# A change to a kernel

A Trainium2 kernel in raw Bass. Each change is traced through the code before it is run; then its result is given, and at the end why.

## The inputs

From the reference program:

~~~python
kernel_name = 'mk_adaln_d1_jaxref_r4_f4c4b8'
_drawn_inputs = setup_inputs
def setup_inputs(seed: int=0):
    np.random.seed(seed)
    _w = jnp.asarray
    def _L0_attn_setup():
        import jax, jax.numpy as jnp
        import numpy as np
        B, N, D_IN, D_OUT, H = (2, 512, 256, 256, 16)
        HEAD_DIM = D_OUT // H
        key = jax.random.key(seed)
        ks = jax.random.split(key, 8)
        s = 0.02
        return {'x': jax.random.normal(ks[0], (B, N, D_IN), dtype=jnp.float32), 'Wq': jax.random.normal(ks[1], (D_IN, D_OUT), dtype=jnp.float32) * s, 'Wk': jax.random.normal(ks[2], (D_IN, D_OUT), dtype=jnp.float32) * s, 'Wv': jax.random.normal(ks[3], (D_IN, D_OUT), dtype=jnp.float32) * s, 'Wo': jax.random.normal(ks[4], (D_OUT, D_OUT), dtype=jnp.float32) * s, 'bo': jnp.zeros((D_OUT,), dtype=jnp.float32), 'w': jax.random.uniform(ks[5], (H,), dtype=jnp.float32), 'v': jax.random.uniform(ks[6], (H,), dtype=jnp.float32)}
    _L0_attn_in = _L0_attn_setup()
    def _L0_ffn_setup():
        import jax, jax.numpy as jnp
        import numpy as np
        B, S, D = (4, 1024, 256)
        DD = 4 * D
        N_EXPERTS = 8
        CAPACITY = 1.0
        LN_EPS = 1e-05
        key = jax.random.key(seed)
        ks = jax.random.split(key, 8)
        s1 = 1.0 / np.sqrt(D)
        s2 = 1.0 / np.sqrt(DD)
        return {'x': jax.random.normal(ks[0], (B, S, D), jnp.float32), 'gate_w': jax.random.normal(ks[1], (N_EXPERTS, D), jnp.float32) * 0.02, 'ln_w': jnp.ones((D,), jnp.float32), 'ln_b': jnp.zeros((D,), jnp.float32), 'fc1s': jax.random.normal(ks[2], (N_EXPERTS, DD, D), jnp.float32) * s1, 'b1s': jax.random.normal(ks[3], (N_EXPERTS, DD), jnp.float32) * s1, 'fc2s': jax.random.normal(ks[4], (N_EXPERTS, D, DD), jnp.float32) * s2, 'b2s': jax.random.normal(ks[5], (N_EXPERTS, D), jnp.float32) * s2}
    _L0_ffn_in = _L0_ffn_setup()
    _L0_c = _w((lambda *s: np.random.randn(*s).astype(np.float32) * 0.05)(2, 256))
    _L0_wmod = _w((lambda *s: np.random.randn(*s).astype(np.float32) * 0.05)(256, 6 * 256) * 256 ** (-0.5))
    _d = {'L0_attn_x': _L0_attn_in['x'], 'L0_attn_Wq': _L0_attn_in['Wq'], 'L0_attn_Wk': _L0_attn_in['Wk'], 'L0_attn_Wv': _L0_attn_in['Wv'], 'L0_attn_Wo': _L0_attn_in['Wo'], 'L0_attn_bo': _L0_attn_in['bo'], 'L0_attn_w': _L0_attn_in['w'], 'L0_attn_v': _L0_attn_in['v'], 'L0_ffn_gate_w': _L0_ffn_in['gate_w'], 'L0_ffn_ln_w': _L0_ffn_in['ln_w'], 'L0_ffn_ln_b': _L0_ffn_in['ln_b'], 'L0_ffn_fc1s': _L0_ffn_in['fc1s'], 'L0_ffn_b1s': _L0_ffn_in['b1s'], 'L0_ffn_fc2s': _L0_ffn_in['fc2s'], 'L0_ffn_b2s': _L0_ffn_in['b2s'], 'L0_c': _L0_c, 'L0_wmod': _L0_wmod}
    _x0 = _d['L0_attn_x']
    _d['L0_attn_x'] = jax.random.normal(jax.random.fold_in(jax.random.key(seed), 1), (2, 2048, 256), dtype=_x0.dtype)
    del _x0
    return _d
def setup_inputs(seed=0):
    import zlib
    import numpy as np
    out = dict(_drawn_inputs(seed))
    spreads = {'L0_attn_bo': (0.0, 0.322), 'L0_ffn_ln_w': (1.0, 0.6), 'L0_ffn_ln_b': (0.0, 2.0)}
    factors = {'L0_attn_Wq': 8.0,
     'L0_attn_Wk': 8.0,
     'L0_attn_Wv': 8.0,
     'L0_attn_Wo': 8.0,
     'L0_attn_w': 8.0,
     'L0_attn_v': 8.0,
     'L0_ffn_b1s': 49.429,
     'L0_ffn_b2s': 64.0}
    for name, (base, spread) in spreads.items():
        noise = np.random.default_rng([zlib.crc32(name.encode()), seed]).standard_normal(out[name].shape)
        drawn = base * np.exp(spread * noise) if base else spread * noise
        out[name] = jnp.asarray(drawn.astype(out[name].dtype))
    for name, factor in factors.items():
        out[name] = (out[name] * factor).astype(out[name].dtype)
    return out
~~~

## The kernel

This version passes the check below. Parts that the changes do not touch are left out, as marked.

~~~python
from contextlib import ExitStack
import concourse.bass as bass
from concourse import mybir
F32 = mybir.dt.float32
BF16 = mybir.dt.bfloat16
I32 = mybir.dt.int32
U32 = mybir.dt.uint32
ALU = mybir.AluOpType
ACT = mybir.ActivationFunctionType
AX = mybir.AxisListType
P = 128
B, N, D = 2, 2048, 256
H = 16
HD = D // H
TOK = B * N
NT = TOK // P
BT = N // P
KC = D // P
E = 8
F = 4 * D
FC = F // P
CAP = TOK // E
# ... lines 23 to 25 left out
LN_GROUP = 4
NG = NT // LN_GROUP
GW = LN_GROUP * P
# ... lines 29 to 31 left out
VW = 32
# ... lines 33 to 35 left out
def adaln_block(nc, x, c_t, wmod, wq, wk, wv, wo, bo, dist_w, dist_v, gate_t, ln_w, ln_b,
                fc1_t, b1, fc2_t, b2, consts, out):
    ctx = ExitStack()
    with ctx:
        def sb(name, shape, dt=F32):
            return ctx.enter_context(nc.sbuf_tensor(name, shape, dt))
        def ps(name, shape, dt=F32):
            return ctx.enter_context(nc.psum_tensor(name, shape, dt))
        def dram(name, shape, dt):
            return nc.dram_tensor(name, shape, dt, kind="Internal").ap()
        q_split = dram("q_split", (3, D, TOK), BF16)
# ... lines 47 to 52 stand in the diff
        region_c = sb("region_c", [P, NT * D])
        region_s = sb("region_s", [P, 4096])
        region_t = sb("region_t", [P, 4096])
        region_o = sb("region_o", [P, 4096])
# ... lines 57 to 63 stand in the diff
        mask_full = bconst[:, C_FULL:C_FULL + P]
        same_expert = bconst[:, C_SAME:C_SAME + P]
        rows_before = bconst[:, C_BELOW:C_BELOW + P]
        tile_of = bconst[:, C_TILE:C_TILE + NT * E]
# ... lines 68 to 75 left out
        b1_sb = sb("b1_sb", [P, E, FC])
        moments = sb("moments", [P, NT, 2])
        rstd = sb("rstd", [P, NT])
        stacks = region_s[:, :].bitcast(BF16).rearrange("p (b w t) -> p b w t", b=B, w=2)
# ... lines 80 to 85 stand in the diff
                src = q_split[s, bass.ds(h * HD, HD), t0:t0 + N]
                src = bass.AP(tensor=src.tensor, offset=src.offset, ap=[[0, copies], *src.ap])
                sp.dma_start(stacks[first * HD:(first + copies) * HD, b, 0, :], src).then_inc(loaded[b], 16)
            for first, count in ((0, 3), (3, 3), (6, 2)):
                src = k_split[0:count, bass.ds(h * HD, HD), t0:t0 + N]
                sp.dma_start(stacks[first * HD:(first + count) * HD, b, 1, :], src).then_inc(loaded[b], 16)
            src = factor_rows[bass.ds(h, 1), 0:N]
            sp.dma_start(factors[:, b, :], bass.AP(tensor=src.tensor, offset=src.offset, ap=[[1, P], [1, N]])).then_inc(loaded[b], 16)
        with ExitStack() as st, nc.Block() as block:
            sem = lambda name: st.enter_context(nc.semaphore(name))
            ld_x = [sem(f"ld_x{i}") for i in range(4)]
# ... lines 97 to 107 left out
            PB, SPLITS = 3, 4
            psum_xt = st.enter_context(nc.psum_tensor("psum_xt", [P, KC, GW], F32))
            psum_proj = st.enter_context(nc.psum_tensor("psum_proj", [P, PB, GW], F32))
# ... lines 111 to 129 left out
            stats = st.enter_context(nc.sbuf_tensor("stats", [P, NT, 6], F32))
            gtmp = region_p[:, 1536:2048].rearrange("p (i d) -> p i d", i=2)
            XQ = NT // 4
            N_REST = 6
            @block.sync
            def _(sp):
# ... lines 136 to 143 left out
                for u in range(4 * NG):
# ... lines 145 to 155 left out
                    dst = (q_split, k_split)[which]
# ... lines 157 to 161 left out
            def _(pool):
# ... lines 163 to 206 left out
                def deviation(i):
                    act.wait_ge(var_done, i + 1)
                    nc.scalar.activation(rstd[:, i * XQ:(i + 1) * XQ], rstd[:, i * XQ:(i + 1) * XQ],
                                         ACT.Sqrt).then_inc(sqrt_done, 1)
# ... lines 211 to 245 left out
            def _(dve):
# ... lines 247 to 307 left out
                def gate_rows(n):
# ... lines 309 to 318 left out
                    dst = gates[:, b, 2, :] if i else attn_gate[:, b, :]
# ... lines 320 to 352 left out
            def _(pe):
# ... lines 354 to 384 left out
                for g in range(NG):
# ... lines 386 to 406 left out
                    if 1 <= g < 1 + 2 * B:
                        mod_rows(g - 1)
        attention(nc, locals())
# ... lines 410 to 416 stand in the diff
    ROUNDS = 17
    GROUPS = 2 * B
    NR = ROUNDS * GROUPS
    BATCHES = (4, 4, 4, 5)
    NBT = GROUPS * len(BATCHES)
# ... lines 422 to 428 stand in the diff
    for region, counts in packing:
        starts = [sum(counts[:m]) * P for m in range(len(counts))]
        rows.update({nb - 1: region[:, at:at + nb * P] for nb, at in zip(counts, starts)})
    sums = region_o[:, 3584:4096].rearrange("p (i w t) -> p i w t", i=2, w=2)
    weight_slots = [region_p[:, i * SW:(i + 1) * SW] for i in range(4)] + [region_o[:, i * SW:(i + 1) * SW] for i in range(5)]
    firsts = ((12, 13, 14, 15), (8, 9, 10, 11))
    seconds = ((3, 2, 1, 0), (7, 6, 5, 4))
# ... lines 436 to 442 left out
        count = -(-nb // (SW // P))
# ... lines 444 to 450 left out
    NS = len(slots)
    slots_of = [[s for s in range(NS) if slots[s][0] == n] for n in range(NTL)]
    first_of = [min(s for s in range(NS) if tiles[slots[s][0]][0] == b) for b in range(B)]
    last_of = [max(s for s in range(NS) if tiles[slots[s][0]][0] == b) for b in range(B)]
    before = [sum(hi - lo for _, lo, hi in slots[:s]) for s in range(NS)]
    due = [at / STREAMS - LEAD for at in before]
    ready = [max(due[s] + (slots[s][2] - slots[s][1]) / STREAMS for s in slots_of[n]) for n in range(NTL)]
    def block_of(r, j):
        long, short = firsts[r // ROUNDS % 2][j], seconds[r // ROUNDS % 2][j]
# ... lines 460 to 465 left out
    for g in range(GROUPS):
        for m, size in enumerate(BATCHES):
            batch_of += [g * len(BATCHES) + m] * size
            batch_end.append(len(batch_of) - 1)
# ... lines 470 to 492 stand in the diff
    events += [(ready[n] + 1.0, "negate", n) for n in pools]
    events += [(ready[n] + 1.01, "prelu", n) for n in prelus]
    events += [(ready[n] + 1.3, "pshift", n) for n in pools]
    events += [(ready[n] + (2.4 if n in pools else 1.2), "mask", n) for n in range(NTL)]
    events.sort()
    order_of_all = sorted((t + h * NR, what, j, h) for h in range(H) for t, what, j in events)
    mask_order = [n for _, what, n in events if what == "mask"]
    masked_to = [mask_order.index(n) + 1 for n in range(NTL)]
    for kind in ("shift", "relu", "negate", "prelu", "pshift"):
        order = [n for _, what, n in events if what == kind]
# ... lines 503 to 508 left out
    with ExitStack() as st, nc.Block() as block:
        sem = lambda name: st.enter_context(nc.semaphore(name))
        score_done, scaled = sem("score_done"), sem("scaled")
# ... lines 512 to 557 stand in the diff
                    b, t = tiles[n]
                    if j == first_of[b]:
                        pe.wait_ge(loaded[b], h * LOADS + LOADS)
                    pe.wait_ge(scaled, h * NS + (FREE_SCALED + j - SB + 1))
                    nc.tensor.matmul(score_ps[:, j % SB, 0:(hi - lo) * P], stacks[:, b, 0, t * P:(t + 1) * P],
                                     stacks[:, b, 1, lo * P:hi * P], start=True, stop=True).then_inc(score_done, 1)
                elif what == "turn":
# ... lines 565 to 576 stand in the diff
                    g = j // len(BATCHES)
                    b = g // 2
                    if j % len(BATCHES) == 0:
                        pe.wait_ge(pv_saved, h * GROUPS + (FREE_SAVED + g))
                        if g % 2 == 0:
                            pe.wait_ge(values_done[b], h + 1)
                    pe.wait_ge(exp_done, h * NR + (FREE_EXP + batch_end[j] + 1))
                    for r in range(NR):
                        if batch_of[r] == j:
                            for q in range(STREAMS):
                                t, k, short = block_of(r, q)
# ... lines 588 to 599 stand in the diff
            act.sem_inc(exp_done, FREE_EXP)
            act.sem_inc(pv_saved, FREE_SAVED)
            def emit(what, j, h):
                if what == "values":
                    act.wait_ge(pv_done, h * NBT + (FREE_PV - NBT + NBT // B * (j + 1)))
                    nc.scalar.copy(vblock[:, j, :, 0:HD], vals[:, j * BT:(j + 1) * BT, bass.ds(h * HD, HD)]).then_inc(values_done[j], 1)
                elif what == "turn":
# ... lines 607 to 613 stand in the diff
                    lo, hi = m * nb // 2, (m + 1) * nb // 2
                    act.wait_ge(scaled, h * NS + (FREE_SCALED + max(s for s in slots_of[n] if slots[s][1] < hi) + 1))
                    row = rows[tiles[n][1]][:, lo * P:hi * P]
# ... lines 617 to 629 stand in the diff
                    b, t = tiles[n]
                    if j == first_of[b]:
# ... lines 632 to 639 left out
                    nc.vector.tensor_tensor_reduce(out=rows[t][:, lo * P:hi * P], in0=score_ps[:, j % SB, 0:(hi - lo) * P],
                                                   in1=factors[:, b, u0:u0 + (hi - lo) * P], scale=1.0,
                                                   scalar=maxima[:, place - 1, n:n + 1] if place else 0.0, op0=ALU.mult, op1=ALU.max,
                                                   accum_out=maxima[:, place, n:n + 1]).then_inc(scaled, 1)
                elif what == "shift":
# ... lines 645 to 666 stand in the diff
                if what == "negate":
                    wait_top(pool, n, h)
                    nc.gpsimd.tensor_scalar(maxima[:, 4, n:n + 1], top(n), -1.0, 0.0, ALU.mult, ALU.add).then_inc(negated, 1)
                elif what == "prelu":
                    row = rows[tiles[n][1]]
                    nc.gpsimd.tensor_scalar(row, row, LARGEST, 0.0, ALU.min, ALU.max).then_inc(relu_pool, 1)
                elif what == "pshift":
                    if n in prelus:
                        pool.wait_ge(relu_pool, h * len(prelus) + (prelus.index(n) + 1))
                    else:
                        pool.wait_ge(relu_act, h * (2 * len(relus)) + 2 * (relus.index(n) + 1))
                    pool.wait_ge(negated, h * len(pools) + (pools.index(n) + 1))
                    row = rows[tiles[n][1]]
                    nc.gpsimd.tensor_scalar(row, row, maxima[:, 4, n:n + 1], 1.0, ALU.add, ALU.mult).then_inc(shifted_pool, 1)
                elif what == "mask":
                    if n in dshifts:
                        pool.wait_ge(shifted, h * len(dshifts) + (dshifts.index(n) + 1))
                    else:
                        pool.wait_ge(shifted_pool, h * len(pools) + (pools.index(n) + 1))
                    t = tiles[n][1]
                    diagonal = rows[t][:, t * P:(t + 1) * P]
                    nc.gpsimd.affine_select(out=diagonal, in_=diagonal, pattern=[[-1, P]], compare_op=ALU.is_ge, fill=MASKED,
                                            base=P - 1, channel_multiplier=-1).then_inc(masked, 1)
            over_heads(emit)
def mixture(nc, o):
    g_ = lambda *names: [o[k] for k in names]
    x, out, normed, fc1_t, fc2_t, b2 = g_("x", "out", "normed", "fc1_t", "fc2_t", "b2")
# ... lines 694 to 699 stand in the diff
    G = NT // GT
    GB = G // B
    COLS = NT * E
    LOW = 32
    HIGH = CAP // LOW
    DIGITS = 15
# ... lines 706 to 713 stand in the diff
        gbh_done, base_done, normed_done = sem("gbh_done"), sem("base_done"), sem("normed_done")
        st_out, st_normed, st_scores = sem("st_out"), sem("st_normed"), sem("st_scores")
        dve_step, cleared = sem("dve_step2"), sem("cleared2")
        centred, exped, scores_done, scores_turned = sem("centred"), sem("exped"), sem("scores_done"), sem("scores_turned")
        counted, totalled, places_done, places_turned = sem("counted"), sem("totalled"), sem("places_done"), sem("places_turned")
        onehot_done, tokens_mm, tokens_done, idx_moved = sem("onehot_done"), sem("tokens_mm"), sem("tokens_done"), sem("idx_moved")
        ld_weights, gathered = [sem("ld_weights0"), sem("ld_weights1")], [sem("gathered0"), sem("gathered1")]
        idx_copied, y_turned, yt_done = sem("idx_copied"), sem("y_turned"), sem("yt_done")
        fc1_mm, gelu_done, fc2_mm, o_done, scattered = sem("fc1_mm"), sem("gelu_done"), sem("fc2_mm"), sem("o_done"), sem("scattered")
        sum_done, kept_done, gw_step, bits_set = sem("sum_done"), sem("kept_done"), sem("gw_step"), sem("bits_set")
        var_done, sqrt_done = [sem("var1_done"), sem("var2_done")], [sem("sqrt1_done"), sem("sqrt2_done")]
# ... lines 725 to 745 stand in the diff
        found = st.enter_context(nc.sbuf_tensor("found", [P, 2 + 2 * TRIES], I32))
        threshold, digit_found = found[:, 0:1], found[:, 1:2]
        candidates, next_ones = found[:, 2:2 + TRIES], found[:, 2 + TRIES:2 + 2 * TRIES]
# ... lines 749 to 763 stand in the diff
        sides = st.enter_context(nc.sbuf_tensor("sides", [P, B, E, EC], F32))
        kept = st.enter_context(nc.sbuf_tensor("kept", [P, 2, B, EC], F32))
# ... lines 766 to 776 left out
        def over_experts(eng, emit):
# ... lines 778 to 780 left out
            emit(E - 2, E // 2 - 1, 0, True, False)
            emit(E - 1, E // 2 - 1, 1, False, False)
        def at(e, base=0):
# ... lines 784 to 793 stand in the diff
                sp.dma_start(out[t0 * P:t1 * P, :].rearrange("(t p) d -> p t d", p=P), base[:, t0:t1, :]).then_inc(st_out, 16)
                sp.wait_ge(normed_done, g + 1)
                sp.dma_start(normed[t0 * P:t1 * P, 0:D].rearrange("(t p) d -> p t d", p=P), nrm[:, t0:t1, :]).then_inc(st_normed, 16)
            def load(e, i):
                src = fc1_t[at(e), :, :]
                sp.dma_start(w1_sb[i], src.rearrange("o (k p) f -> p (o k) f", p=P)).then_inc(ld_weights[i], 16)
                src = fc2_t[at(e), :, :]
                sp.dma_start(w2_sb[i], src.rearrange("o (f p) d -> p (o f) d", p=P)).then_inc(ld_weights[i], 16)
                src = b2[at(e), :]
# ... lines 803 to 812 left out
            with sp.Fori(0, E // 2 - 1) as i:
                for j in range(2):
                    sp.wait_ge(sum_done, i * (2 * EC) + (2 + (j + 1) * EC))
                    load(2 * i + (2 + j), j)
# ... lines 817 to 844 stand in the diff
                            pe.wait_ge(h2t_done, KC * (g - 1) + k + 1)
# ... lines 846 to 853 stand in the diff
                    else:
                        pe.wait_ge(cleared, 1)
                    for k in range(KC):
                        for i in range(GT):
# ... lines 858 to 865 stand in the diff
                    nc.tensor.transpose(small_ps[:, 0:P], gate_t_sb[:, g % 2, :], ident[:, :]).then_inc(gate_back, 1)
# ... lines 867 to 890 left out
            def turn(n, i):
# ... lines 892 to 896 left out
            def emit(e, n, i, ahead, gathers):
                pe.wait_ge(ld_weights[i], n * 48 + 48)
                pe.wait_ge(yt_done, e * KC + KC)
                for f in range(FC):
                    pe.wait_ge(gelu_done, e * FC + (f + 1))
                    for k in range(KC):
                        last = nc.tensor.matmul(fc1_ps[f % 2][:, :], w1_sb[i][:, k, f * P:(f + 1) * P], yt[:, i, k, :],
                                                start=(k == 0), stop=(k == KC - 1))
                    last.then_inc(fc1_mm, 1)
                if ahead:
                    turn(n + i, 1 - i)
                for c in range(EC):
                    pe.wait_ge(sum_done, e * EC + (c + 1))
                    for f in range(FC):
                        if c == 0 and f >= FC - 2:
                            pe.wait_ge(gelu_done, e * FC + (f + 3))
                        last = nc.tensor.matmul(fc2_ps[c % 2][:, 0:D], hidden[:, f, c * P:(c + 1) * P], w2_sb[i][:, f, :],
                                                start=(f == 0), stop=(f == FC - 1))
                    last.then_inc(fc2_mm, 1)
# ... lines 916 to 918 left out
        def _(act):
            act.sem_inc(gelu_done, 2)
# ... lines 921 to 958 stand in the diff
                    last.then_inc(normed_done, 1)
            act.wait_ge(centred, 1)
            nc.scalar.activation(scores[:, :, :, :], scores[:, :, :, :], ACT.Exp).then_inc(exped, 1)
            nc.scalar.copy(row_f[:, :], row_of).then_inc(row_copied, 1)
# ... lines 963 to 965 left out
            def emit(e, n, i, ahead, gathers):
                for f in range(FC):
                    act.wait_ge(fc1_mm, e * FC + (f + 1))
                    nc.scalar.activation(hidden[:, f, :], fc1_ps[f % 2][:, :], ACT.Gelu_apprx_tanh,
                                         bias=b1_sb[:, at(e), f].rearrange("p o -> p o")).then_inc(gelu_done, 1)
            over_experts(act, emit)
        @block.vector
        def _(dve):
# ... lines 974 to 982 left out
            def norm(lvl, g, src):
                t0, t1 = g * GT, (g + 1) * GT
# ... lines 985 to 990 left out
                nc.vector.tensor_scalar_add(rst[:, lvl, t0:t1], mom[:, lvl, t0:t1, 1], EPS).then_inc(var_done[lvl], 1)
            def rest_of_norm(lvl, g, done):
                t0, t1 = g * GT, (g + 1) * GT
# ... lines 994 to 1023 stand in the diff
            dve.wait_ge(logits_done, G)
            every = scores[:, :, :, :].rearrange("p h t e -> p (h t) e")
            step(nc.vector.tensor_reduce(row_stat[:, 0, :], every, AX.X, ALU.max))
            nc.vector.tensor_tensor(every, every, row_stat[:, 0, :].unsqueeze(2).to_broadcast([P, NT, E]), ALU.subtract).then_inc(centred, 1)
# ... lines 1028 to 1096 left out
            def emit(e, n, i, ahead, gathers):
# ... lines 1098 to 1124 left out
        def _(pool):
            nc.gpsimd.iota(bits[:, :, :], [[0, DIGITS], [1, TRIES]], base=1, channel_multiplier=0).then_inc(bits_set, 1)
            nc.gpsimd.iota(powers[:, :, :], [[2, DIGITS], [0, TRIES]], base=0, channel_multiplier=0).then_inc(bits_set, 1)
            for s in range(G + 3):
                if s < G:
                    g = s
                    t0, t1 = g * GT, (g + 1) * GT
# ... lines 1132 to 1150 left out
            def emit(e, n, i, ahead, gathers):
                for c in range(EC):
                    pool.wait_ge(o_done, e * EC + (c + 1))
                    pool.sem_inc(passed_pool, 1)
                    nc.gpsimd.indirect_dma_start(out, bass.IndirectOffsetOnAxis(ap=idx_cur[:, i, c:c + 1], axis=0),
                                                 o_sb[:, i, c, :], None, compute_op=ALU.add).then_inc(scattered, 16)
                pool.wait_ge(scattered, e * (16 * EC) + 16 * EC)
                pool.sem_inc(passed_pool, 1)
                if gathers:
                    gather(e + 2, i)
# ... lines 1161 to 1205 left out
~~~

## The check

Each version is built for the chip and then run in the instruction-level simulator with its race detector on. The run must end, and the outputs must be finite and agree with the reference within bounds. A version can fail by a data race, a semaphore race, a deadlock, NaN or inf, wrong values, a read of memory that it has not written, or a refusal by the build. The simulator fills memory that was never written with NaN and refuses most reads of bytes that still belong to an earlier tile. The race detector takes semaphore waits and drains, with what follows from them, as order. Queue order serves between TensorE's matmuls and transposes, except in the row-tile case below; on another engine it does not order a compute instruction's write after an earlier compute instruction's read, whatever the distance. It also counts as data races, when nothing orders them, two engines on one PSUM bank and 32-partition quadrant, reads included; two matmuls from different row tiles of one tiling mode into one bank and quadrant; and two Pool instructions in which different Q7 cores both read or both write the same 16 partitions, the cores being counted from each operand's start partition. A wait on an engine's compute instruction covers its earlier compute instructions. Most reads of SBUF or PSUM bytes last written under another tensor's name are refused, padding included.

## Change 1, to the kernel above

~~~diff
--- before.py
+++ after.py
@@ -47,6 +47,7 @@
         k_split = dram("k_split", (3, D, TOK), BF16)
         factor_rows = dram("factor_rows", (H, RW), F32)
         normed = dram("normed", (TOK, NW), F32)
+        heads_out = dram("heads_out", (H, VW, TOK), F32)
         region_x = sb("region_x", [P, NT * D])
         region_a = sb("region_a", [P, 8192])
         region_v = sb("region_v", [P, NT * D])
@@ -57,7 +58,7 @@
         region_p = sb("region_p", [P, 2048])
         xs = region_x[:, :].rearrange("p (t d) -> p t d", d=D)
         vals = region_v[:, :].rearrange("p (t d) -> p t d", d=D)
-        context = region_c[:, :].rearrange("p (t d) -> p t d", d=D)
+        context = region_c[:, :].rearrange("p (g k t) -> p g k t", g=NG, k=KC)
         ident = sb("ident", [P, P])
         bconst = sb("bconst", [P, C_W], BF16)
         ident_b = bconst[:, C_ID:C_ID + P]
@@ -80,6 +81,31 @@
         factors = region_t[:, :].rearrange("p (b t) -> p b t", b=B)
         vblock = sb("vblock", [P, B, BT, VW])
         loaded = [ctx.enter_context(nc.semaphore("loaded0")), ctx.enter_context(nc.semaphore("loaded1"))]
+        dumped = ctx.enter_context(nc.semaphore("dumped"))
+        ld_heads = [ctx.enter_context(nc.semaphore(f"ld_heads{g}")) for g in range(NG)]
+        ctx_normed = ctx.enter_context(nc.semaphore("ctx_normed"))
+        ld_x2 = [ctx.enter_context(nc.semaphore(f"ld_x2_{i}")) for i in range(4)]
+        sums_of = [region_t[:, 0:1024], region_t[:, 1024:2048], region_s[:, 0:1024], region_s[:, 1024:2048]]
+        sums_of += [region_a[:, g * 1024:(g + 1) * 1024] for g in range(NG // B, NG)]
+        def load_heads(sp, g, k):
+            src = heads_out[k * (H // KC):(k + 1) * (H // KC), 0:HD, g * GW:(g + 1) * GW]
+            sp.dma_start(context[:, g, k, :], src).then_inc(ld_heads[g], 16)
+        def load_sums(sp, g, k):
+            src = heads_out[k * (H // KC):(k + 1) * (H // KC), HD, g * GW:(g + 1) * GW]
+            src = bass.AP(tensor=src.tensor, offset=src.offset, ap=[src.ap[0], [0, HD], src.ap[1]])
+            sp.dma_start(sums_of[g][:, k * GW:(k + 1) * GW], src).then_inc(ld_heads[g], 16)
+        def load_x2(sp, x, i):
+            quarter = NT // 4
+            sp.dma_start(xs[:, i * quarter:(i + 1) * quarter, :],
+                         x[i * quarter * P:(i + 1) * quarter * P, :].rearrange("(t p) d -> p t d", p=P)).then_inc(ld_x2[i], 16)
+        HEADS_LOADS = 16 * 2 * KC
+        def normalise(nc, dve, g, inverted):
+            done = g % (NG // B) + 1
+            dve.wait_ge(ld_heads[g], HEADS_LOADS)
+            nc.vector.reciprocal(sums_of[g], sums_of[g]).then_inc(inverted, 1)
+            dve.wait_ge(inverted, done)
+            both = context[:, g, :, :].rearrange("p k t -> p (k t)")
+            nc.vector.tensor_tensor(both, both, sums_of[g], ALU.mult).then_inc(ctx_normed, 1)
         def load_head(sp, h, b):
             t0 = b * N
             for first, s, copies in ((0, 0, 3), (3, 1, 3), (6, 2, 2)):
@@ -410,7 +436,8 @@
         mixture(nc, locals())
 def attention(nc, o):
     region_x, region_a, region_o, region_p = (o[k] for k in ("region_x", "region_a", "region_o", "region_p"))
-    vals, context, ident = o["vals"], o["context"], o["ident"]
+    x, vals, ident, heads_out = o["x"], o["vals"], o["ident"], o["heads_out"]
+    dumped, load_heads, load_sums, load_x2, normalise = (o[k] for k in ("dumped", "load_heads", "load_sums", "load_x2", "normalise"))
     stacks, factors, vblock, loaded, load_head = (o[k] for k in ("stacks", "factors", "vblock", "loaded", "load_head"))
     SB, SW = 4, 512
     STREAMS = 4
@@ -422,7 +449,6 @@
     TB = 3
     LEAD = 18.5
     PV_LAG = 2.3
-    BACK_LAG = 3.2
     LOADS = 7 * 16
     packing = ((region_x, (16, 15, 14, 13, 6)), (region_a, (12, 11, 10, 9, 8, 7, 5, 2)), (region_o[:, 2560:3584], (4, 3, 1)))
     rows = {}
@@ -470,23 +496,17 @@
     in_batch = [r - (batch_end[k - 1] + 1 if k else 0) for r, k in enumerate(batch_of)]
     def weight(r):
         return weight_slots[in_batch[r] + (4 if batch_of[r] % 2 else 0)]
-    back_time = [(g + 1) * ROUNDS - 1 + PV_LAG + BACK_LAG for g in range(GROUPS)]
-    ring = sorted([(float(r), "turn", r) for r in range(NR)] + [(t % NR, "back", g) for g, t in enumerate(back_time)])
-    NRING = len(ring)
-    assert NRING % TB == 0
-    ring_at = {(what, j): m for m, (_, what, j) in enumerate(ring)}
     dshifts = [n for n in range(NTL) if tiles[n][1] in ON_DVE]
     relus = [n for n in range(NTL) if tiles[n][1] in RELU_ON_ACT]
     pools = [n for n in range(NTL) if tiles[n][1] not in ON_DVE]
     prelus = [n for n in pools if n not in relus]
-    FREE_SCALED, FREE_TURNED, FREE_EXP, FREE_PV, FREE_SAVED, FREE_BACK, FREE_NORM = SB, NR // 2, TB, NBT, 1, 2, 1
+    FREE_SCALED, FREE_TURNED, FREE_EXP, FREE_PV, FREE_SAVED = SB, NR // 2, TB, NBT, 1
     events = [(float(r), "turn", r) for r in range(NR)]
     events += [(due[s], "score", s) for s in range(NS)]
     events += [(batch_end[k] + PV_LAG, "pv", k) for k in range(NBT)]
     events += [((g + 1) * ROUNDS - 1 + PV_LAG + 0.9, "save", g) for g in range(GROUPS)]
-    events += [(back_time[g], "back", g) for g in range(GROUPS)]
-    events += [(back_time[g] + 0.6, "recip", g) for g in range(GROUPS)]
-    events += [(back_time[g] + 1.7, "norm", g) for g in range(GROUPS)]
+    events += [((g + 1) * ROUNDS - 1 + PV_LAG + 1.4, "dump", g) for g in range(GROUPS)]
+    events += [(due[last_of[b]] + 1, "load", b) for b in range(B)]
     events += [(NR // B * (b + 1) - 1 + PV_LAG + 1.1 - NR, "values", b) for b in range(B)]
     events += [(ready[n] + 0.35, "shift", n) for n in dshifts]
     events += [(ready[n] + 0.5 + 0.6 * m, "relu", 2 * n + m) for n in relus for m in range(2)]
@@ -512,46 +532,52 @@
         shifted, relu_act, relu_pool, negated, shifted_pool, masked = (
             sem("shifted"), sem("relu_act"), sem("relu_pool"), sem("negated"), sem("shifted_pool"), sem("masked"))
         turned, exp_done, pv_done, pv_saved = sem("turned"), sem("exp_done"), sem("pv_done"), sem("pv_saved")
-        back_done, recip_done, norm_done = sem("back_done"), sem("recip_done"), sem("norm_done")
+        inverted = sem("inverted")
         values_done = [sem("values_done0"), sem("values_done1")]
         score_ps = st.enter_context(nc.psum_tensor("score_ps", [P, SB, SW], F32))
         turn_ps = st.enter_context(nc.psum_tensor("turn_ps", [P, TB, SW], F32))
         pv_ps = st.enter_context(nc.psum_tensor("pv_ps", [P, 4, P], F32))
         maxima = st.enter_context(nc.sbuf_tensor("maxima", [P, 5, NTL], F32))
-        crec = st.enter_context(nc.sbuf_tensor("crec", [P, 2, 2, STREAMS], F32))
         def top(n):
             return maxima[:, len(slots_of[n]) - 1, n:n + 1]
         def wait_top(eng, n, h):
             eng.wait_ge(scaled, h * NS + (FREE_SCALED + slots_of[n][-1] + 1))
-        def wait_ring(eng, what, j, h):
-            if what == "back" and j == GROUPS - 1 and h == H - 1:
-                return
-            m = ring_at[what, j]
-            _, kind, i = ring[m - TB]
-            back = 0 if m >= TB else 1
-            if what == "back" and j == GROUPS - 1:
-                back -= 1
-            if kind == "turn":
-                eng.wait_ge(exp_done, h * NR + (FREE_EXP + i + 1 - back * NR))
-            else:
-                if i == GROUPS - 1:
-                    back += 1
-                eng.wait_ge(norm_done, h * GROUPS + (FREE_NORM + i + 1 - back * GROUPS))
+        def over_heads(emit):
+            for _, what, j, h in order_of_all:
+                emit(what, j, h)
         @block.sync
         def _(sp):
             load_head(sp, 0, 1)
-            for h in range(H - 1):
-                for b in range(B):
-                    sp.wait_ge(scaled, h * NS + (FREE_SCALED + last_of[b] + 1))
-                    load_head(sp, h + 1, b)
-        def over_heads(emit):
-            for _, what, j, h in order_of_all:
-                emit(what, j, h)
+            def emit(what, j, h):
+                if what == "load" and h < H - 1:
+                    sp.wait_ge(scaled, h * NS + (FREE_SCALED + last_of[j] + 1))
+                    load_head(sp, h + 1, j)
+                elif what == "dump":
+                    sp.wait_ge(pv_saved, h * GROUPS + (FREE_SAVED + j + 1))
+                    for w, (first, step) in enumerate(((firsts[j % 2][0], P), (seconds[j % 2][0], -P))):
+                        dst = heads_out[h, :, (j // 2 * BT + first) * P:(j // 2 * BT + first + 1) * P]
+                        dst = bass.AP(tensor=dst.tensor, offset=dst.offset, ap=[[step, STREAMS], *dst.ap])
+                        sp.dma_start(dst, sums[:, j % 2, w, :]).then_inc(dumped, 16)
+                    if (h, j) == (H // KC, 0):
+                        sp.wait_ge(dumped, 32 * GROUPS * h)
+                        for g in range(NG):
+                            load_heads(sp, g, 0)
+                    if (h, j) == (H - 1, 1):
+                        sp.wait_ge(scaled, h * NS + (FREE_SCALED + last_of[0] + 1))
+                        sp.wait_ge(dumped, 32 * (GROUPS * h + 2))
+                        for g in range(NG // B):
+                            load_heads(sp, g, 1)
+                            for k in range(KC):
+                                load_sums(sp, g, k)
+                    if (h, j) == (H - 1, 2):
+                        sp.wait_ge(turned, FREE_TURNED + H * NR - ROUNDS)
+                        for i in range(3):
+                            load_x2(sp, x, i)
+            over_heads(emit)
         @block.tensor
         def _(pe):
             pe.sem_inc(turned, FREE_TURNED)
             pe.sem_inc(pv_done, FREE_PV)
-            pe.sem_inc(back_done, FREE_BACK)
             def emit(what, j, h):
                 if what == "score":
                     n, lo, hi = slots[j]
@@ -565,12 +591,12 @@
                     b = j // (NR // B)
                     if j % ROUNDS == 0:
                         pe.wait_ge(masked, h * NTL + max(masked_to[number[b, block_of(j, q)[0]]] for q in range(STREAMS)))
-                    wait_ring(pe, what, j, h)
+                    pe.wait_ge(exp_done, h * NR + (FREE_EXP + j + 1 - TB))
                     for q in range(STREAMS):
                         t, k, short = block_of(j, q)
                         if short and k == 0:
                             pe.wait_ge(masked, h * NTL + masked_to[number[b, t]])
-                        last = nc.tensor.transpose(turn_ps[:, ring_at[what, j] % TB, q * P:(q + 1) * P],
+                        last = nc.tensor.transpose(turn_ps[:, (h * NR + j) % TB, q * P:(q + 1) * P],
                                                    rows[t][:, k * P:(k + 1) * P], ident[:, :])
                     last.then_inc(turned, 1)
                 elif what == "pv":
@@ -588,12 +614,6 @@
                                 last = nc.tensor.matmul(pv_ps[VW * q:VW * (q + 1), short, :], vblock[:, b, k, :],
                                                         weight(r)[:, q * P:(q + 1) * P], start=(k == 0), stop=(k == t))
                     last.then_inc(pv_done, 1)
-                elif what == "back":
-                    pe.wait_ge(pv_saved, h * GROUPS + (FREE_SAVED + j + 1))
-                    wait_ring(pe, what, j, h)
-                    for w in range(2):
-                        last = nc.tensor.transpose(turn_ps[:, ring_at[what, j] % TB, w * P:(w + 1) * P], sums[:, j % 2, w, :], ident[:, :])
-                    last.then_inc(back_done, 1)
             over_heads(emit)
         @block.scalar
         def _(act):
@@ -607,7 +627,7 @@
                     act.wait_ge(turned, h * NR + (FREE_TURNED + j + 1))
                     if in_batch[j] == 0:
                         act.wait_ge(pv_done, h * NBT + (FREE_PV + batch_of[j] - 1))
-                    nc.scalar.activation(weight(j), turn_ps[:, ring_at[what, j] % TB, :], ACT.Exp).then_inc(exp_done, 1)
+                    nc.scalar.activation(weight(j), turn_ps[:, (h * NR + j) % TB, :], ACT.Exp).then_inc(exp_done, 1)
                 elif what == "relu":
                     n, m = j // 2, j % 2
                     nb = tiles[n][1] + 1
@@ -617,13 +637,13 @@
                     nc.scalar.activation(row, row, ACT.Relu).then_inc(relu_act, 1)
                 elif what == "save":
                     act.wait_ge(pv_done, h * NBT + (FREE_PV + len(BATCHES) * (j + 1)))
-                    act.wait_ge(back_done, h * GROUPS + (FREE_BACK + j - 1))
+                    if h or j >= 2:
+                        act.wait_ge(dumped, 32 * (h * GROUPS + j - 1))
                     nc.scalar.copy(sums[:, j % 2, :, :], pv_ps[:, 0:2, ::-1]).then_inc(pv_saved, 1)
             over_heads(emit)
         @block.vector
         def _(dve):
             dve.sem_inc(scaled, FREE_SCALED)
-            dve.sem_inc(norm_done, FREE_NORM)
             def emit(what, j, h):
                 if what == "score":
                     n, lo, hi = slots[j]
@@ -645,22 +665,9 @@
                     wait_top(dve, j, h)
                     row = rows[tiles[j][1]]
                     nc.vector.tensor_scalar(row, row, 0.0, top(j), ALU.max, ALU.subtract).then_inc(shifted, 1)
-                elif what == "recip":
-                    dve.wait_ge(back_done, h * GROUPS + (FREE_BACK + j + 1))
-                    turned_back = turn_ps[:, ring_at["back", j] % TB, 0:2 * P].rearrange("p (w q d) -> p w q d", w=2, q=STREAMS)
-                    nc.vector.reciprocal(crec[:, j % 2, :, :], turned_back[:, :, :, HD]).then_inc(recip_done, 1)
-                elif what == "norm":
-                    b = j // 2
-                    dve.wait_ge(recip_done, h * GROUPS + (j + 1))
-                    turned_back = turn_ps[:, ring_at["back", j] % TB, 0:2 * P].rearrange("p (w q d) -> p w q d", w=2, q=STREAMS)
-                    for w, at in enumerate((b * BT + firsts[j % 2][0], b * BT + seconds[j % 2][-1])):
-                        src, inv = turned_back[:, w, :, 0:HD], crec[:, j % 2, w, :]
-                        if w == 1:
-                            src, inv = src[:, ::-1, :], inv[:, ::-1]
-                        last = nc.vector.tensor_tensor(context[:, at:at + STREAMS, bass.ds(h * HD, HD)], src,
-                                                       inv.unsqueeze(2).to_broadcast([P, STREAMS, HD]), ALU.mult)
-                    last.then_inc(norm_done, 1)
             over_heads(emit)
+            for g in range(NG // B):
+                normalise(nc, dve, g, inverted)
         @block.gpsimd
         def _(pool):
             def emit(what, n, h):
@@ -694,6 +701,8 @@
     xs, context, ident, gates, gate_sb = g_("xs", "context", "ident", "gates", "gate_sb")
     wo_gated, bo_gated, lnw_sb, lnb_sb, b1_sb = g_("wo_gated", "bo_gated", "lnw_sb", "lnb_sb", "b1_sb")
     same_expert, rows_before, tile_of, row_of = g_("same_expert", "rows_before", "tile_of", "row_of")
+    dumped, load_heads, load_sums, load_x2, normalise = g_("dumped", "load_heads", "load_sums", "load_x2", "normalise")
+    ld_x, ctx_normed, region_c = g_("ld_x2", "ctx_normed", "region_c")
     region_a, region_v, region_s, region_t, region_o, region_p, region_x = g_(
         "region_a", "region_v", "region_s", "region_t", "region_o", "region_p", "region_x")
     GT = 4
@@ -706,8 +715,7 @@
     TRIES = 3
     with ExitStack() as st, nc.Block() as block:
         sem = lambda name: st.enter_context(nc.semaphore(name))
-        ld_x = [sem(f"ld_x2_{i}") for i in range(4)]
-        xb_done, ctx_turned, ctxt_done, proj_done = sem("xb_done"), sem("ctx_turned"), sem("ctxt_done"), sem("proj_done")
+        xb_done, proj_done, inverted = sem("xb_done"), sem("proj_done"), sem("inverted2")
         x2_done, rstd1_done, z_done, h2_done, rstd2_done = sem("x2_done"), sem("rstd1_done"), sem("z_done"), sem("h2_done"), sem("rstd2_done")
         h2_turned, h2t_done, gate_mm, gate_saved, gate_back, logits_done = (
             sem("h2_turned"), sem("h2t_done"), sem("gate_mm"), sem("gate_saved"), sem("gate_back"), sem("logits_done"))
@@ -725,21 +733,20 @@
         passed_pool = sem("passed_pool2")
         high_done, row_copied = sem("high_done"), sem("row_copied")
         bank = [st.enter_context(nc.psum_tensor(f"bank{i}", [P, 512], F32)) for i in range(8)]
-        ctx_ps, h2_ps, gate_ps, small_ps = bank[0:2], bank[2:4], bank[6], bank[7]
-        proj_ps = [bank[4 + i][:, :].rearrange("p (t d) -> p t d", d=D) for i in range(2)]
+        h2_ps, gate_ps, small_ps = bank[2:4], bank[6], bank[7]
+        proj_ps = [[bank[at + i][:, :].rearrange("p (t d) -> p t d", d=D) for i in range(2)] for at in (4, 0)]
         y_ps, fc1_ps, fc2_ps = bank[0:2], bank[2:4], bank[4:6]
-        ctxt = region_s[:, 0:2048].rearrange("p (i k t) -> p i k t", i=2, k=KC)
         h2t = region_s[:, 2048:4096].rearrange("p (i k t) -> p i k t", i=2, k=KC)
         h2 = region_a[:, :].rearrange("p (t d) -> p t d", d=D)
         base = region_v[:, :].rearrange("p (t d) -> p t d", d=D)
-        nrm = context
-        stats = region_t[:, 0:NT * 6].rearrange("p (t s) -> p t s", s=6)
-        mom = region_t[:, 192:192 + 2 * NT * 2].rearrange("p (l t s) -> p l t s", l=2, s=2)
-        rst = region_t[:, 320:320 + 2 * NT].rearrange("p (l t) -> p l t", l=2)
-        nmr = region_t[:, 384:384 + 2 * NT].rearrange("p (l t) -> p l t", l=2)
-        gate_t_sb = region_t[:, 512:512 + 2 * P].rearrange("p (i t) -> p i t", i=2)
-        scores = region_t[:, 1024:1024 + COLS].rearrange("p (h t e) -> p h t e", h=2, e=E)
-        row_stat = region_t[:, 1280:1280 + 2 * NT].rearrange("p (i t) -> p i t", i=2)
+        nrm = region_c[:, :].rearrange("p (t d) -> p t d", d=D)
+        stats = region_t[:, 2048:2048 + NT * 6].rearrange("p (t s) -> p t s", s=6)
+        mom = region_t[:, 2240:2240 + 2 * NT * 2].rearrange("p (l t s) -> p l t s", l=2, s=2)
+        rst = region_t[:, 2368:2368 + 2 * NT].rearrange("p (l t) -> p l t", l=2)
+        nmr = region_t[:, 2432:2432 + 2 * NT].rearrange("p (l t) -> p l t", l=2)
+        gate_t_sb = region_t[:, 2560:2560 + 2 * P].rearrange("p (i t) -> p i t", i=2)
+        scores = region_t[:, 3072:3072 + COLS].rearrange("p (h t e) -> p h t e", h=2, e=E)
+        row_stat = region_t[:, 3328:3328 + 2 * NT].rearrange("p (i t) -> p i t", i=2)
         def tokens(i):
             return region_p[:, i * 256:(i + 1) * 256]
         scores_t, above, equal, chosen, run, zeros, trash = (tokens(i) for i in range(7))
@@ -749,15 +756,15 @@
         bits = st.enter_context(nc.sbuf_tensor("bits", [P, DIGITS, TRIES], I32))
         count_b = st.enter_context(nc.sbuf_tensor("count_b", [P, 2 * TRIES + 4], BF16))
         count_f = st.enter_context(nc.sbuf_tensor("count_f", [P, 4], F32))
-        high = region_t[:, 1536:1536 + COLS // 2].bitcast(BF16)
-        low = region_t[:, 1664:1664 + COLS // 2].bitcast(BF16)
+        high = region_t[:, 3584:3584 + COLS // 2].bitcast(BF16)
+        low = region_t[:, 3712:3712 + COLS // 2].bitcast(BF16)
         place_i = region_p[:, 0:3 * COLS].bitcast(I32).rearrange("p (i c) -> p i c", i=3)
-        high_hot = region_t[:, 2048:4096].bitcast(BF16).rearrange("p (r c) -> p r c", r=HIGH)
+        high_hot = region_t[:, 0:2048].bitcast(BF16).rearrange("p (r c) -> p r c", r=HIGH)
         low_hot = region_o[:, :].bitcast(BF16).rearrange("p (r c) -> p r c", r=LOW)
         token_of = region_s[:, :].bitcast(BF16).rearrange("p (s r c) -> p s r c", r=HIGH, s=2)
         row_f = st.enter_context(nc.sbuf_tensor("row_f", [P, 1], F32))
         idx_low = st.enter_context(nc.sbuf_tensor("idx_low", [LOW, E, HIGH], U32))
-        idx_f = region_t[0:LOW, 1792:1792 + E * HIGH].rearrange("p (e r) -> p e r", e=E)
+        idx_f = region_t[0:LOW, 3840:3840 + E * HIGH].rearrange("p (e r) -> p e r", e=E)
         powers = st.enter_context(nc.sbuf_tensor("powers", [P, DIGITS, TRIES], I32))
         idx_all = st.enter_context(nc.sbuf_tensor("idx_all", [P, E, EC], U32))
         idx_cur = st.enter_context(nc.sbuf_tensor("idx_cur", [P, 2, EC], U32))
@@ -784,10 +791,12 @@
             return bass.ds(e + base, 1) if not isinstance(e, int) else slice(e + base, e + base + 1)
         @block.sync
         def _(sp):
-            XQ = NT // 4
-            for i in range(4):
-                sp.dma_start(xs[:, i * XQ:(i + 1) * XQ, :],
-                             x[i * XQ * P:(i + 1) * XQ * P, :].rearrange("(t p) d -> p t d", p=P)).then_inc(ld_x[i], 16)
+            load_x2(sp, x, 3)
+            sp.wait_ge(dumped, 32 * H * NG // B)
+            for g in range(GB, G):
+                load_heads(sp, g, 1)
+                for k in range(KC):
+                    load_sums(sp, g, k)
             for g in range(G):
                 t0, t1 = g * GT, (g + 1) * GT
                 sp.wait_ge(base_done, g + 1)
@@ -817,28 +826,19 @@
             sp.wait_ge(scattered, 16 * EC * E)
         @block.tensor
         def _(pe):
-            for s in range(G + 5):
+            for s in range(G + 4):
                 if s < G:
                     g = s
-                    for k in range(KC):
-                        if g:
-                            pe.wait_ge(ctxt_done, KC * (g - 1) + k + 1)
-                        for i in range(GT):
-                            last = nc.tensor.transpose(ctx_ps[k][:, i * P:(i + 1) * P],
-                                                       context[:, g * GT + i, k * P:(k + 1) * P], ident[:, :])
-                        last.then_inc(ctx_turned, 1)
-                if 0 <= s - 1 < G:
-                    g = s - 1
-                    pe.wait_ge(ctxt_done, KC * (g + 1))
-                    if g:
-                        pe.wait_ge(x2_done, g)
+                    pe.wait_ge(ctx_normed, g + 1)
+                    if g >= 2:
+                        pe.wait_ge(x2_done, g - 1)
                     for i in range(GT):
                         for k in range(KC):
-                            last = nc.tensor.matmul(proj_ps[i // 2][:, i % 2, :], ctxt[:, g % 2, k, i * P:(i + 1) * P],
+                            last = nc.tensor.matmul(proj_ps[g % 2][i // 2][:, i % 2, :], context[:, g, k, i * P:(i + 1) * P],
                                                     wo_gated[:, g // GB, k, :], start=(k == 0), stop=(k == KC - 1))
                     last.then_inc(proj_done, 1)
-                if 0 <= s - 3 < G:
-                    g = s - 3
+                if 0 <= s - 2 < G:
+                    g = s - 2
                     pe.wait_ge(h2_done, g + 1)
                     for k in range(KC):
                         if g:
@@ -846,8 +846,8 @@
                         for i in range(GT):
                             last = nc.tensor.transpose(h2_ps[k][:, i * P:(i + 1) * P], h2[:, g * GT + i, k * P:(k + 1) * P], ident[:, :])
                         last.then_inc(h2_turned, 1)
-                if 0 <= s - 4 < G:
-                    g = s - 4
+                if 0 <= s - 3 < G:
+                    g = s - 3
                     pe.wait_ge(h2t_done, KC * (g + 1))
                     if g:
                         pe.wait_ge(gate_saved, g)
@@ -858,8 +858,8 @@
                             last = nc.tensor.matmul(gate_ps[32 * i:32 * i + E, 0:P], gate_sb[:, k, :],
                                                     h2t[:, g % 2, k, i * P:(i + 1) * P], start=(k == 0), stop=(k == KC - 1))
                     last.then_inc(gate_mm, 1)
-                if 0 <= s - 5:
-                    g = s - 5
+                if 0 <= s - 4:
+                    g = s - 4
                     pe.wait_ge(gate_saved, g + 1)
                     if g:
                         pe.wait_ge(logits_done, g)
@@ -921,38 +921,31 @@
             def deviation(lvl, g):
                 act.wait_ge(var_done[lvl], g + 1)
                 nc.scalar.activation(rst[:, lvl, g * GT:(g + 1) * GT], rst[:, lvl, g * GT:(g + 1) * GT], ACT.Sqrt).then_inc(sqrt_done[lvl], 1)
-            for s in range(G + 5):
-                if s < G:
-                    g = s
-                    for k in range(KC):
-                        act.wait_ge(ctx_turned, KC * g + k + 1)
-                        if g >= 2:
-                            act.wait_ge(proj_done, g - 1)
-                        nc.scalar.copy(ctxt[:, g % 2, k, :], ctx_ps[k][:, :]).then_inc(ctxt_done, 1)
+            for s in range(G + 4):
+                if 0 <= s - 1 < G:
+                    deviation(0, s - 1)
                 if 0 <= s - 2 < G:
-                    deviation(0, s - 2)
-                if 0 <= s - 3 < G:
-                    deviation(1, s - 3)
-                    g = s - 3
+                    deviation(1, s - 2)
+                    g = s - 2
                     for k in range(KC):
                         act.wait_ge(h2_turned, KC * g + k + 1)
                         if g >= 2:
                             act.wait_ge(gate_mm, g - 1)
                         nc.scalar.copy(h2t[:, g % 2, k, :], h2_ps[k][:, :]).then_inc(h2t_done, 1)
-                if 0 <= s - 2 < G:
-                    g = s - 2
+                if 0 <= s - 1 < G:
+                    g = s - 1
                     act.wait_ge(rstd1_done, g + 1)
                     for t in range(g * GT, (g + 1) * GT):
                         last = nc.scalar.activation(h2[:, t, :], xs[:, t, :], ACT.Identity, bias=nmr[:, 0, t:t + 1], scale=rst[:, 0, t:t + 1])
                     last.then_inc(z_done, 1)
-                if 0 <= s - 4 < G:
-                    g = s - 4
+                if 0 <= s - 3 < G:
+                    g = s - 3
                     act.wait_ge(gate_mm, g + 1)
                     if g >= 2:
                         act.wait_ge(gate_back, g - 1)
                     nc.scalar.copy(gate_t_sb[:, g % 2, :], gate_ps[:, 0:P]).then_inc(gate_saved, 1)
-                if 0 <= s - 3 < G:
-                    g = s - 3
+                if 0 <= s - 2 < G:
+                    g = s - 2
                     act.wait_ge(rstd2_done, g + 1)
                     for t in range(g * GT, (g + 1) * GT):
                         last = nc.scalar.activation(nrm[:, t, :], h2[:, t, :], ACT.Identity, bias=nmr[:, 1, t:t + 1], scale=rst[:, 1, t:t + 1])
@@ -994,30 +987,32 @@
                 dve.wait_ge(sqrt_done[lvl], g + 1)
                 step(nc.vector.reciprocal(rst[:, lvl, t0:t1], rst[:, lvl, t0:t1]))
                 nc.vector.scalar_tensor_tensor(nmr[:, lvl, t0:t1], mom[:, lvl, t0:t1, 0], -1.0, rst[:, lvl, t0:t1], ALU.mult, ALU.mult).then_inc(done, 1)
-            for s in range(G + 5):
+            for s in range(G + 4):
+                if 0 <= s - 1 < G:
+                    rest_of_norm(0, s - 1, rstd1_done)
                 if 0 <= s - 2 < G:
-                    rest_of_norm(0, s - 2, rstd1_done)
-                if 0 <= s - 3 < G:
-                    rest_of_norm(1, s - 3, rstd2_done)
-                if 0 <= s - 1 < G:
-                    g = s - 1
+                    rest_of_norm(1, s - 2, rstd2_done)
+                if 0 <= s < G:
+                    g = s
                     t0, t1 = g * GT, (g + 1) * GT
                     dve.wait_ge(proj_done, g + 1)
                     dve.wait_ge(xb_done, g + 1)
-                    nc.vector.tensor_tensor(xs[:, t0:t0 + 2, :], xs[:, t0:t0 + 2, :], proj_ps[0], ALU.add)
-                    nc.vector.tensor_tensor(xs[:, t0 + 2:t1, :], xs[:, t0 + 2:t1, :], proj_ps[1], ALU.add).then_inc(x2_done, 1)
+                    nc.vector.tensor_tensor(xs[:, t0:t0 + 2, :], xs[:, t0:t0 + 2, :], proj_ps[g % 2][0], ALU.add)
+                    nc.vector.tensor_tensor(xs[:, t0 + 2:t1, :], xs[:, t0 + 2:t1, :], proj_ps[g % 2][1], ALU.add).then_inc(x2_done, 1)
                     dve.wait_ge(x2_done, g + 1)
                     norm(0, g, xs)
-                if 0 <= s - 2 < G:
-                    g = s - 2
+                if 0 <= s - 1 < G:
+                    g = s - 1
                     b, t0, t1 = g // GB, g * GT, (g + 1) * GT
                     dve.wait_ge(z_done, g + 1)
                     step(nc.vector.tensor_tensor(h2[:, t0:t1, :], h2[:, t0:t1, :], gates[:, b, 1, :].unsqueeze(1).to_broadcast([P, GT, D]), ALU.mult))
                     nc.vector.tensor_tensor(h2[:, t0:t1, :], h2[:, t0:t1, :], gates[:, b, 0, :].unsqueeze(1).to_broadcast([P, GT, D]), ALU.add).then_inc(h2_done, 1)
                     dve.wait_ge(h2_done, g + 1)
                     norm(1, g, h2)
-                if 0 <= s - 5:
-                    g = s - 5
+                if GB <= s + 1 < G:
+                    normalise(nc, dve, s + 1, inverted)
+                if 0 <= s - 4:
+                    g = s - 4
                     dve.wait_ge(gate_back, g + 1)
                     nc.vector.tensor_copy(scores[:, :, 2 * g:2 * g + 2, :].rearrange("p h t e -> p t h e"),
                                           small_ps[:, 0:P].rearrange("p (t h r) -> p t h r", t=2, h=2)[:, :, :, 0:E]).then_inc(logits_done, 1)
~~~

### Trace

1. The diff, in its order.
- New DRAM `heads_out` (16, 32, 4096). `context` becomes (g k t) over `region_c`.
- New semaphores `dumped`, `ld_heads[8]`, `ctx_normed`, `ld_x2[4]`. `sums_of` lies in `region_t`, `region_s` and `region_a`. New helpers are `load_heads`, `load_sums`, `load_x2` and `normalise`.
- Attention: the turn ring, "back", "recip", "norm", `crec` and their semaphores go. "dump" and "load" events arrive, and turn slots become `(h * NR + j) % TB`.
- Sync queue: dumps of `sums`, early loads of context, sums and x.
- ScalarE "save" waits on `dumped`. VectorE normalises groups 0 to 3 at the end.
- Mixture: the context transposes go, `proj_ps` is doubled (banks 4,5 and 0,1), small tensors move to the upper half of `region_t`, `high_hot` moves to the lower half, and stages shift by one.

2. Does the dump address the right tokens? `sums` partition 32q+d is stream q, column d. For w=0 the base is `firsts[j%2][0]` with step +P; for w=1 it is `seconds[j%2][0]` with step -P, so q=3 reaches `seconds[..][3]`. The removed norm reversed q from `seconds[..][-1]`, which is the same map. The copy still applies `::-1` on tokens. The DRAM pattern is (4, 32, 128) against 128x128 in SBUF, with partitions in dim 0 only. Addresses agree.

3. Do the loads rebuild the projection operand? For k, heads 8k to 8k+7 times 16 rows give partition (h%8)*16+d, which is feature h*16+d inside chunk k. `load_sums` repeats row HD=16 sixteen times per head through a zero step on the source, which is legal. Each goes to 512 columns, two per group, matching `both` of 1024. `ld_heads[g]` collects 2 context loads and 2 sum loads, 64 = `HEADS_LOADS`. The wait is for the full total.

4. Are the overwritten buffers free? `region_t[:, 0:2048]` is `factors` for b=0 and `region_s[:, 0:2048]` is `stacks` for b=0 (4096 bf16). Before filling them, sync waits for `scaled` at `last_of[0]` of head 15; VectorE's score follows `score_done`, so TensorE's read is covered. `load_head` issues nothing at h=15. For x, quarters 0 to 2 are columns 0:6144 of `region_x`, holding rows 15, 14, 13 and part of 12. They are last transposed in group 2, and the wait `FREE_TURNED + H * NR - ROUNDS` is exactly the end of group 2. Row 5 (7424:8192), used by group 3, falls in quarter 3, loaded in the next block.

5. Turn slots: global turn n waits `exp_done` >= 3 + n + 1 - 3 = n+1. With the initial 3, that means exps 0 to n-3 are done, the last user of slot n%3. For n=3 this is 4, one exp. NR=68 is not a multiple of 3, but the slot uses the global index on both sides, so head changes are covered.

6. Does the sync queue block itself? Dump times are near 19.7, 36.7, 53.7 and 70.7 in each head, while loads follow the last score of each b. Each wait concerns an event earlier than its entry. The wait on `turned` at (15,2) does not need dump (15,3). No cycle appears.

7. Now the save and the reuse of `sums[:, j % 2]`. The lines are `act.wait_ge(dumped, 32 * (h * GROUPS + j - 1))` and, on sync, two `.then_inc(dumped, 16)` per dump. Number dumps n = 4h+j. Save n needs dumps 0 to n-2 landed. Which dumps can already be incrementing? Dump n-1 is issued after `pv_saved` counts save n-1; for n below 63 sync does not wait for dump n-2 between them. First trips: save 0 and save 1 have no `dumped` wait. Dumps 0 and 1 (four DMAs) can therefore be in flight together. Save 2 waits for 32. The count can reach 32 with increments of dump 1 in place of some of dump 0's, while a DMA of dump 0 is still reading `sums[:, 0]`. The Trainium skill's page DMA: Bandwidth & Descriptors says completion is not FIFO per issuing engine, and that two in-flight DMAs sharing a semaphore can satisfy the earlier wait too soon.

8. Does anything else close that? Removed `back_done` was an engine increment; it ordered TensorE's read against the save. `pv_done` tells nothing of the dump. Middle trip n=32, that is (8,0): the save waits for 992 = 31 dumps, while dump 31 may already be posting towards 1024. Same ambiguity. Last trip n=63: wait 1984 = 62 dumps, with dump 62 possibly in flight. Before this last trip nothing on ScalarE or sync separates them; here sync waits for 1984 at (15,1), before it issues dump 62.

9. The wait at (8,0) follows the issue of dump 32: `sp.wait_ge(dumped, 32 * GROUPS * h)` = 1024, while 1056 can have been issued. Increments of dump 32 can stand in for dump 31, whose head 7 rows `load_heads(sp, g, 0)` reads from DRAM. At (15,1) the wait is 32*62 = 1984, exactly what was issued, so that one is exact; so is 2048 in the mixture.

10. Mixture pipeline. TensorE at s=2 reuses banks 4,5 after `x2_done` 1, given by VectorE at s=0. VectorE at s=3 normalises group 4, before TensorE's s=4 wait for `ctx_normed` 5; the last is s=6, group 7. `inverted2` counts 1 to 4. `h2` groups 4 to 7 share columns with `sums_of`, but h2 of g follows proj of g, which follows `ctx_normed`. `nrm` overwrites context group g after the same chain. Stages s-1 to s-4 end at s=11 with g=7. The small tensors moved to the upper half end at 3968 of 4096, clear of `sums_of` at 0:2048. No failure here.

11. Weighing: addressing, slots and the new pipeline hold. The sliding wait on `dumped`, first at save (0,2), can be met by increments of either of two unordered dumps. It exists on every head, and the (8,0) load repeats it. The bytes involved would also form a data race, but the ambiguous wait comes first. The forecast is a semaphore race; what speaks for a pass is only a checker that takes one queue's completions as ordered.

Verdict before the run: it fails with a semaphore race (chance of passing: 27 in 100).

### Result

The version was refused by the build.

~~~text
ValueError: I-1115: neuron-cc cannot compile the DMA traced at kernel.py:560. Its destination access pattern on heads_out is [[-128, 4], [4096, 32], [1, 128]] ([step, count] in elements, after Bass reshaped it to match the other side), starting at element 384. Dim 0 has a step of -128, and only a later dim may step backwards through DRAM. Issue one DMA for each step of dim 0, or copy in forward order and reorder afterwards (a matmul with a flipped identity reverses the partitions of finite values).
  line 1199, in kernel: r = run_bass_kernel_spmd(nc, [arrays], core_ids=[0])
~~~

## Trying a fix

The message refuses the dump's destination: [[-128, 4], [4096, 32], [1, 128]] at element 384 is head 0, group 0, w=1. There `seconds[0][0]` is 3, and 3 * 128 = 384, while the change's `[[step, STREAMS], *dst.ap]` puts step -P in dim 0. Step 2 checked the addresses, not this limit. The q dim cannot move inward, since q and d are both SBUF partitions, so w=1 needs four DMAs, one for each 32-partition stream. The pair (firsts, seconds) balances the blocks and stays. A dump then counts 5 * 16 = 80, so every threshold on `dumped` must change. Among those are the lines in which steps 7 to 9 find a second slip: increments of dump n-1 can stand in for dump n-2. One semaphore per half of `sums` mends it. Save n waits for its n // 2 earlier dumps of that parity, and the later one cannot be issued before that wait.

~~~diff
--- before.py
+++ after.py
@@ -82,5 +82,5 @@
         vblock = sb("vblock", [P, B, BT, VW])
         loaded = [ctx.enter_context(nc.semaphore("loaded0")), ctx.enter_context(nc.semaphore("loaded1"))]
-        dumped = ctx.enter_context(nc.semaphore("dumped"))
+        dumped = [ctx.enter_context(nc.semaphore(f"dumped{i}")) for i in range(2)]
         ld_heads = [ctx.enter_context(nc.semaphore(f"ld_heads{g}")) for g in range(NG)]
         ctx_normed = ctx.enter_context(nc.semaphore("ctx_normed"))
@@ -555,15 +555,21 @@
                 elif what == "dump":
                     sp.wait_ge(pv_saved, h * GROUPS + (FREE_SAVED + j + 1))
-                    for w, (first, step) in enumerate(((firsts[j % 2][0], P), (seconds[j % 2][0], -P))):
-                        dst = heads_out[h, :, (j // 2 * BT + first) * P:(j // 2 * BT + first + 1) * P]
-                        dst = bass.AP(tensor=dst.tensor, offset=dst.offset, ap=[[step, STREAMS], *dst.ap])
-                        sp.dma_start(dst, sums[:, j % 2, w, :]).then_inc(dumped, 16)
+                    first = j // 2 * BT + firsts[j % 2][0]
+                    dst = heads_out[h, :, first * P:(first + 1) * P]
+                    dst = bass.AP(tensor=dst.tensor, offset=dst.offset, ap=[[P, STREAMS], *dst.ap])
+                    sp.dma_start(dst, sums[:, j % 2, 0, :]).then_inc(dumped[j % 2], 16)
+                    for q in range(STREAMS):
+                        t = j // 2 * BT + seconds[j % 2][q]
+                        sp.dma_start(heads_out[h, :, t * P:(t + 1) * P],
+                                     sums[VW * q:VW * (q + 1), j % 2, 1, :]).then_inc(dumped[j % 2], 16)
                     if (h, j) == (H // KC, 0):
-                        sp.wait_ge(dumped, 32 * GROUPS * h)
+                        for i in range(2):
+                            sp.wait_ge(dumped[i], 80 * B * h)
                         for g in range(NG):
                             load_heads(sp, g, 0)
                     if (h, j) == (H - 1, 1):
                         sp.wait_ge(scaled, h * NS + (FREE_SCALED + last_of[0] + 1))
-                        sp.wait_ge(dumped, 32 * (GROUPS * h + 2))
+                        for i in range(2):
+                            sp.wait_ge(dumped[i], 80 * (B * h + 1))
                         for g in range(NG // B):
                             load_heads(sp, g, 1)
@@ -639,5 +645,5 @@
                     act.wait_ge(pv_done, h * NBT + (FREE_PV + len(BATCHES) * (j + 1)))
                     if h or j >= 2:
-                        act.wait_ge(dumped, 32 * (h * GROUPS + j - 1))
+                        act.wait_ge(dumped[j % 2], 80 * (h * B + j // 2))
                     nc.scalar.copy(sums[:, j % 2, :, :], pv_ps[:, 0:2, ::-1]).then_inc(pv_saved, 1)
             over_heads(emit)
@@ -793,5 +799,6 @@
         def _(sp):
             load_x2(sp, x, 3)
-            sp.wait_ge(dumped, 32 * H * NG // B)
+            for i in range(2):
+                sp.wait_ge(dumped[i], 80 * H * B)
             for g in range(GB, G):
                 load_heads(sp, g, 1)
~~~

No dump destination steps backwards now, and each stream lands at the same tokens as before. Per parity the waits are 1280 at (8,0), 2480 at (15,1) and 2560 in the mixture. At (8,0) dump 32 may already count, but only after dump 30 was awaited by its save, so it is ordered after the counted ones. The new risks are the recount and one more semaphore. A fault in the early loads or the shifted mixture may still be hidden behind the refusal. Chance of passing: 75 in 100.

The patched version passed the check.

The run confirms that the refusal is gone and that the dumps, the recounted waits and the shifted mixture pass together; the patched version was not run on a chip. The patch cures the fault for the check and keeps the change, at the price of five DMAs for each dump instead of two. The try says that w=1 needs four DMAs; that holds while the reversal stays in the dump, and the message names a second way, to copy in forward order and reorder afterwards. The split of `dumped` by parity was not tested alone, so no run proves that the single semaphore would have failed. No other printed line steps backwards through DRAM.

## Why change 1 failed

The rule comes from the build's message: in a DMA's access pattern on DRAM, a later dim may step backwards, but dim 0 may not. The w=0 DMA steps forward and is not the one named.

Before the change no DMA carried this reversal. The "norm" code undid it on VectorE, with `src[:, ::-1, :]` and `inv[:, ::-1]`, on the way into `context` in SBUF.

On a chip. The build refuses this version, so no program exists and nothing reaches a chip.

The trace in hindsight. Step 2 went wrong. It worked out "step -P" for w=1, checked token order and the SBUF partitions, and ended "Addresses agree". It took a pattern that names the right elements for one that can be compiled. Writing the pattern out would have shown a negative step in the outermost dim, which is worth a question even to a reader who does not know the rule. Step 11 repeats the error where it says that the addressing holds. It also says that the ambiguous wait comes first and forecasts a semaphore race, but the build's refusal came before any wait could be checked.

Steps 7 to 9 describe a shared-count hazard on `dumped`. Their sums (992, 1024, 1056, 1984) recount correctly, and for n below 63 the increments of dump n-1 are ordered neither after the save's wait nor after all those it counts. No run tests it, because the build refused the version first and the patched version counts on `dumped[j % 2]`. There each save waits for every earlier dump of its parity. At (8,0) increments of dump 32 may already be in the count of `dumped[0]`, but they are ordered after those of dump 30 and the earlier ones of that parity, so the wait is safe.

To carry over. When a change hand-builds a DRAM pattern for a DMA, write out every [step, count] pair and check that dim 0 does not step backwards, before judging the semaphores around it.
